# A change to a kernel

A Trainium2 kernel in raw Bass. Each change is traced through the code before it is run; then its result is given, and at the end why.

## The inputs

From the reference program:

~~~python
kernel_name = 'mk_early_fusion_d2_tok_img768_r4_1d703c'
~~~

The reference program's inputs, by name, type and shape:

~~~text
x: float32 [32, 3, 128, 128]
txt: float32 [32, 32, 192]
L0_tok_weight: float32 [192, 3, 16, 16]
L0_tok_move_bias: float32 [3]
L0_attn_Wq: float32 [192, 192]
L0_attn_bq: float32 [192]
L0_attn_Wk: float32 [192, 192]
L0_attn_bk: float32 [192]
L0_attn_Wv: float32 [192, 192]
L0_attn_bv: float32 [192]
L0_attn_Wo: float32 [192, 192]
L0_attn_bo: float32 [192]
L0_ffn_slots: float32 [64, 192]
L0_ffn_scale: float32 [64]
L0_ffn_fc1_weight: float32 [64, 192, 768]
L0_ffn_fc1_bias: float32 [64, 768]
L0_ffn_fc2_weight: float32 [64, 768, 192]
L0_ffn_fc2_bias: float32 [64, 192]
L0_ffn_norm_weight: float32 [192]
L1_attn_Wq: float32 [192, 192]
L1_attn_Wk: float32 [192, 192]
L1_attn_Wv: float32 [192, 192]
L1_ffn_Wr: float32 [192, 8]
L1_ffn_W1: float32 [8, 192, 768]
L1_ffn_b1: float32 [8, 768]
L1_ffn_W2: float32 [8, 768, 192]
L1_ffn_b2: float32 [8, 192]
~~~

## The kernel

This version passes the check below. Parts that the changes do not touch are left out, as marked.

~~~python
from contextlib import ExitStack
import itertools
import numpy as np
import concourse.bass as bass
from concourse import mybir
F32 = mybir.dt.float32
BF16 = mybir.dt.bfloat16
F32R = mybir.dt.float32r
ALU = mybir.AluOpType
ACT = mybir.ActivationFunctionType
AX = mybir.AxisListType
B = 32
T_IMG, T_TXT = 64, 32
T = T_IMG + T_TXT
D = 192
HALF = D // 2
PATCH, CIN = 16, 3
KP = CIN * PATCH * PATCH
KC = KP // 128
NH, DH = 12, 16
HH = NH // 2
HPAD = 32
# ... lines 23 to 27 left out
NS = 64
F = 768
FC = F // 128
GS = 8
NGR = NS // GS
SC = 4
SH = NS // 2
KQ = D // 64
UNIT = 2 * KQ * F
NEARLY = 6
NU = NEARLY + 1
PER = 4
NE = 8
# ... lines 41 to 53 left out
def item(eng, sem, b, per=1):
    eng.wait_ge(sem, b * per + per)
def reused(eng, sem, b, depth, per=1):
    if not isinstance(b, int) or b >= depth:
        eng.wait_ge(sem, b * per - (depth - 1) * per)
def steps(eng, n, stages, unroll=UNROLL, depth=UNROLL):
    last = max(lag for _, lag in stages)
    first = -(-(last + depth) // unroll) * unroll
# ... lines 62 to 66 left out
    with eng.Fori(first // unroll, end) as j:
# ... lines 68 to 70 left out
    for t in range(end * unroll, n + last):
# ... lines 72 to 91 left out
def build(nc, A):
    with ExitStack() as ctx:
# ... lines 94 to 96 left out
        def sb(name, shape, dt=F32):
            return ctx.enter_context(nc.sbuf_tensor(name, shape, dt))
        g.ident = sb("ident", [128, 128])
# ... lines 100 to 117 left out
        g.s_ring = [sem(f"s_ring{i}") for i in range(NU)]
        psum = ctx.enter_context(nc.psum_tensor("psum", [128, 8, 512], F32))
        g.ps = psum
        with ExitStack() as lists:
            def small(name, shape):
                return lists.enter_context(nc.sbuf_tensor(name, shape, F32))
            with ExitStack() as layer0:
# ... lines 125 to 128 left out
                g.slT = small0("slT", [HALF, 2, NS])
                with ExitStack() as weights:
                    def weight(name, shape):
                        return weights.enter_context(nc.sbuf_tensor("a_" + name, shape, F32))
                    g.a0 = dict(wqk=weight("wqk", [HALF + 1, 2, 2 * D]), wv=weight("wv", [HALF + 1, 2, D]),
                                wo=weight("wo", [128, 2, D]), bo=weight("bo", [T, D]), hmask=weight("hmask", [HALF, 2]),
                                sl=weight("sl", [NS, D]), sl_scale=weight("sl_scale", [NS, 1]))
# ... lines 136 to 142 left out
            g.lg = small("t_lg", [T, B, NE])
# ... lines 144 to 172 left out
def expert_weights(nc, g, held):
# ... lines 174 to 185 left out
    g.w_pairs = pairs[:, :, :, :].rearrange("p two k (e d) -> p two k e d", e=NE)
# ... lines 187 to 191 left out
def use_order():
    pairs = [(0, 0)]
    for gr in range(NGR):
        if gr + 1 < NGR:
# ... lines 196 to 200 left out
def load_unit(sp, A, g, u):
    gr, part = ORDER[u]
    src = A["slot_w1"][2 * gr + part] if part < 2 else A["slot_w2"][2 * gr + part - 2]
    sp.dma_start(g.ring[u % NU], src).then_inc(g.s_ring[u % NU], 16)
def load_attention0(sp, A, g):
    w = g.a0
    sp.dma_start(w["sl"][:, :], A["slots"]).then_inc(g.s_slw, 16)
    sp.dma_start(w["sl_scale"][:, :], A["slot_scale"].unsqueeze(1)).then_inc(g.s_slw, 16)
    sp.dma_start(g.nw[:, :], A["norm_w"].unsqueeze(0).broadcast_to([T, D])).then_inc(g.s_slw, 16)
# ... lines 210 to 214 left out
    sp.dma_start(w["bo"][:, :], A["a0_bo"].unsqueeze(0).broadcast_to([T, D])).then_inc(g.s_w0, 16)
    sp.dma_start(w["hmask"][:, :], A["head_mask"]).then_inc(g.s_w0, 16)
def embed(nc, A, g):
    NT = B * T_IMG
    CH = 512
    NCH = NT // CH
    TPC = CH // 128
    SPC = CH // T_IMG
    NRAW = 3
    with ExitStack() as ctx:
        def sem(name):
            return g.phase_sem(name)
        def sb(name, shape, dt=F32):
            return ctx.enter_context(nc.sbuf_tensor(name, shape, dt))
# ... lines 229 to 243 left out
        def _(sp):
# ... lines 245 to 247 left out
            for c in range(NCH):
                if c >= NRAW:
                    sp.wait_ge(s_sign, KC * (c - NRAW + 1))
                sp.dma_start(x_raw[:, c % NRAW, :, :],
                             A["x_patches"][:, :, c * CH:(c + 1) * CH].rearrange("k p n -> p k n")).then_inc(s_x[c], 16)
                if c == 0:
                    sp.dma_start(g.h[T_IMG:T, :, :], A["txt"].rearrange("b t d -> t b d")).then_inc(s_txt, 16)
            sp.dma_start(g.ident[:, :], A["ident"]).then_inc(g.s_const, 16)
            load_attention0(sp, A, g)
        @block.gpsimd
        def _(pool):
            pool.memset(ones[:, :], 1.0 / KP).then_inc(s_ones, 1)
            pool.wait_ge(s_w, 48)
            for c in range(NCH):
                item(pool, s_sign, c, KC)
                tok = x_sign[:, :, c * CH:(c + 1) * CH].rearrange("p k (q j) -> p k q j", j=8)[:, :, :, 0]
                row = x_sign[0:CIN * PATCH, 0, c * CH:(c + 1) * CH].rearrange("p (b i j) -> p b i j", i=8, j=8)
                pool.tensor_scalar(row[:, :, 0, :], row[:, :, 0, :], 0.0, None, ALU.mult).then_inc(s_row, 1)
                item(pool, s_row, c)
                pool.tensor_tensor(tok, tok, keep[:, :].unsqueeze(2).broadcast_to([128, KC, CH // 8]),
                                   ALU.mult).then_inc(s_edge, 1)
        @block.scalar
        def _(act):
# ... lines 271 to 274 left out
            for c in range(NCH):
                act.wait_ge(s_x[c], 16)
                for k in range(KC):
                    act.activation(x_sign[:, k, c * CH:(c + 1) * CH], x_raw[:, c % NRAW, k, :],
# ... lines 279 to 281 left out
        def _(pe):
# ... lines 283 to 288 left out
            with pe.Fori(0, NCH) as c:
                item(pe, s_edge, c)
                for u in range(TPC):
                    pe.wait_ge(s_out, c * (2 * TPC) + 2 * (u + 1))
                    for k in range(KC):
                        mm = pe.matmul(g.ps[:, u, 0:D], x_sign[:, k, bass.ds(c * CH + u * 128, 128)],
# ... lines 295 to 297 left out
        def _(v):
# ... lines 299 to 302 left out
            def scale_tiles(c):
                for u in range(TPC):
                    v.wait_ge(s_tile, c * TPC + u + 1)
                    for i in range(2):
                        b = c * (2 * TPC) + 2 * u + i
                        v.tensor_tensor(g.h[0:T_IMG, bass.ds(b, 1), :],
                                        g.ps[64 * i:64 * i + 64, u, 0:D].unsqueeze(1),
                                        sf[64 * i:64 * i + 64, :].unsqueeze(1), ALU.mult).then_inc(s_out, 1)
# ... lines 311 to 319 left out
def attention0(nc, A, g):
    with ExitStack() as ctx:
        def sem(name):
            return g.phase_sem("a_" + name)
        def sb(name, shape, dt=F32):
            return ctx.enter_context(nc.sbuf_tensor("a_" + name, shape, dt))
# ... lines 326 to 338 left out
        sl_junk = sb("sl_junk", [NS, D])
        sl_n = sb("sl_n", [NS, 4])
# ... lines 341 to 349 left out
        slT_ps = g.ps[0:HALF, 7, 0:2 * NS].rearrange("p (k s) -> p k s", k=2)
# ... lines 351 to 363 left out
        def _(pool):
# ... lines 365 to 368 left out
            def norm_input(b, i):
                reused(pool, s_xTp, b, 2)
                pool.tensor_scalar(xn[:, i % 2, :].unsqueeze(1), g.h[:, bass.ds(b, 1), :], g.rstd[:, bass.ds(b, 1)],
                                   g.nmr[:, bass.ds(b, 1)], ALU.mult, ALU.add).then_inc(s_xn, 1)
            def add_bias(b, i):
                item(pool, s_xn, b)
                hb = g.h[:, bass.ds(b, 1), :]
                pool.tensor_tensor(hb, hb, bo[:, :].unsqueeze(1), ALU.add).then_inc(s_bo, 1)
# ... lines 377 to 421 left out
        def _(v):
            def residual(b, i):
# ... lines 424 to 426 left out
                v.tensor_tensor(hb, bank_out.unsqueeze(1), hb, ALU.add).then_inc(s_res, 1)
# ... lines 428 to 433 left out
            def subtract(b, i):
                item(v, s_mx, b)
                reused(v, s_pTp, b, 2, NG)
                v.tensor_tensor(p[:, i % 2, :, :].rearrange("p (r h) t -> p r h t", r=NG), scores,
                                mx[:, i % 2, :].rearrange("p (r h) -> p r h", r=NG).unsqueeze(3).broadcast_to([T, NG, HG, T]),
                                ALU.subtract).then_inc(s_sub, 1)
            def divide(b, i):
# ... lines 441 to 447 left out
                v.tensor_tensor(packed[:, :, 0:NG, :], turned[:, :, :, 0:DH].rearrange("p r n d -> p n r d"),
                                recip[:, :, :].rearrange("p r n -> p n r").unsqueeze(3).broadcast_to([128, TB, NG, DH]),
# ... lines 450 to 466 left out
        def _(pe):
            pe.wait_ge(g.s_const, 16)
            pe.wait_ge(s_sl, 4)
            for k in range(2):
                mm = pe.transpose(slT_ps[:, k, :], sl[:, k * HALF:(k + 1) * HALF], g.ident[0:NS, 0:NS])
# ... lines 472 to 475 left out
            def transpose_x(b, i):
# ... lines 477 to 479 left out
                for hf in range(2):
                    mm = pe.transpose(bank_x[0:HALF, hf * T:(hf + 1) * T], xn[:, i % 2, hf * HALF:(hf + 1) * HALF],
                                      g.ident[0:T, 0:T])
# ... lines 483 to 503 left out
            def score(b, i):
                item(pe, s_ks, b)
                reused(pe, s_sub, b, 1)
                for hf in range(2):
                    for r in range(NG):
                        rows = slice(HPAD * r, HPAD * r + HPAD)
                        mm = pe.matmul(g.ps[0:T, 3 + r, 2 * hf * T:2 * (hf + 1) * T], qT[rows, i % 2, hf, :],
                                       kT[rows, i % 2, hf, :, :].rearrange("p a t -> p (a t)"), start=True, stop=True,
                                       tile_position=(HPAD * r, 0))
                mm.then_inc(s_sc, 1)
            def turn(b, i, r):
                for j in range(HG):
                    mm = pe.transpose(bank_pT[r][:, j * T:(j + 1) * T], p[:, i % 2, r * HG + j, :], g.ident[0:T, 0:T])
                mm.then_inc(s_pTp, 1)
            def turn_first(b, i):
                item(pe, s_exp, b)
                reused(pe, s_pTs, b, 1, NG)
                turn(b, i, 0)
                turn(b, i, 1)
            def turn_last(b, i):
                pe.wait_ge(s_pTs, b * NG + 1)
                turn(b, i, 2)
            def values(b, i):
                item(pe, s_vs, b)
                item(pe, s_pTs, b, NG)
                reused(pe, s_res, b, 1)
                reused(pe, s_oTs, b, 1)
                for r in range(NG):
                    for j in range(HG):
                        mm = pe.matmul(bank_oT[HPAD * j:HPAD * (j + 1), r, :], vv[:, i, head_at(r, j), :], pT[:, r, j, :],
                                       start=True, stop=True, tile_position=(0, HPAD * j))
                mm.then_inc(s_oTp, 1)
            def output(b, i):
                item(pe, s_oTs, b)
                reused(pe, s_res, b, 1)
                for c in range(2):
                    mm = pe.matmul(bank_out, oT[:, c, :], wo[:, c, :], start=(c == 0), stop=(c == 1))
                mm.then_inc(s_op, 1)
            steps(pe, B, [(values, 4), (score, 2), (transpose_x, 0), (turn_first, 3), (output, 4), (project_q, 1), (turn_last, 3),
                          (project_kv, 1)])
            pe.wait_ge(s_sub, B)
            keep_clock(pe, g, 3)
def soft_moe(nc, A, g):
    with ExitStack() as ctx:
        def sb(name, shape, dt=F32):
            return ctx.enter_context(nc.sbuf_tensor("m_" + name, shape, dt))
        g.yT = sb("yT", [128, KQ, SH, B])
        g.combT = sb("combT", [128, B, T])
        dispatch(nc, A, g)
        g.y2 = sb("y2", [128, B, D])
        slot_ffn(nc, A, g)
        combine(nc, A, g)
def keep_clock(pe, g, n, cols=N_CLOCK):
    pe.wait_ge(g.s_ring[0], 16)
    for _ in range(n):
        pe.matmul(g.ps[:, 3, 0:cols], g.ident[:, :], g.ring[0][:, 0:cols], start=True, stop=True)
def dispatch(nc, A, g):
    NP = B // 2
    CH = 4
    NQ = B // CH
    with ExitStack() as ctx:
        def sem(name):
            return g.phase_sem("d_" + name)
        def sb(name, shape, dt=F32):
            return ctx.enter_context(nc.sbuf_tensor("d_" + name, shape, dt))
        u = sb("u", [T, B, D])
        junk = sb("junk", [T, D])
        xT = sb("xT", [HALF, 2, 2, 2, T])
        lg = sb("lg", [T, B, NS])
# ... lines 573 to 578 stand in the diff
        lg_scale = sb("lg_scale", [T, B])
        ss = sb("ss", [T, B])
        root = sb("root", [T, 2, B])
        t_ms = sb("t_ms", [T, B])
        s_bn = sem("bn")
        (s_neg, s_u, s_sq, s_xTp, s_xTs, s_raw, s_ms, s_root, s_chain, s_scales, s_lg, s_lgT, s_cmx, s_csub, s_cexp,
         s_csum, s_crs, s_c, s_dmx, s_dsub, s_dexp, s_dsum, s_drs, s_d, s_dTp, s_cTp, s_dTs, s_cTs, s_yp, s_ys) = (
             sem(n) for n in ("neg", "u", "sq", "xTp", "xTs", "raw", "ms", "root", "chain", "scales", "lg", "lgT",
                              "cmx", "csub", "cexp", "csum", "crs", "c", "dmx", "dsub", "dexp", "dsum", "drs", "d",
                              "dTp", "cTp", "dTs", "cTs", "yp", "ys"))
        b_x = [g.ps[0:HALF, i, 0:4 * T].rearrange("p (b k t) -> p b k t", b=2, k=2) for i in range(2)]
        raw = g.ps[0:T, 4:8, :].rearrange("p n (b s) -> p (n b) s", s=NS)
        b_lgT = g.ps[0:NS, 0, 0:CH * T].rearrange("p (b t) -> p b t", b=CH)
        b_dT = g.ps[0:T, 1, 0:CH * NS].rearrange("p (b s) -> p b s", b=CH)
        b_cT = g.ps[:, 2, 0:CH * T].rearrange("p (b t) -> p b t", b=CH)
        b_y = g.ps[:, 3, 0:CH * KQ * SH].rearrange("p (b k s) -> p b k s", b=CH, k=KQ)
        block = ctx.enter_context(nc.Block())
        def wide(small, n):
            return small.unsqueeze(2).broadcast_to([small.shape[0], small.shape[1], n])
        def chunk(q):
            return slice(q * CH, (q + 1) * CH)
        @block.vector
        def _(v):
            v.tensor_scalar(neg_mean[:, :], g.lnt[:, 0, :], -0.5, None, ALU.mult).then_inc(s_neg, 1)
            v.tensor_tensor(t_ms[:, :], g.rstd[:, :], g.rstd[:, :], ALU.mult).then_inc(s_chain, 1)
            v.wait_ge(s_chain, 1)
            v.tensor_scalar(t_ms[:, :], t_ms[:, :], -EPS, 1.0 + EPS, ALU.mult, ALU.add).then_inc(s_ms, 1)
            v.wait_ge(s_neg, 1)
            def centre(b, i):
                v.scalar_tensor_tensor(u[:, b, :], g.h[:, b, :], neg_mean[:, b:b + 1], g.nw[:, :],
                                       ALU.add, ALU.mult).then_inc(s_u, 1)
            def spread(b, i):
                if b % 2 == 1:
                    item(v, s_u, b)
                    v.bn_stats(g.stats[:, b, :], u[:, b, :]).then_inc(s_bn, 1)
            few_steps(B, [(centre, 0), (spread, 1)])
            odd = g.stats[:, :, :].rearrange("p (q two) s -> p q two s", two=2)[:, :, 1, :]
            m_a, m_b, var = (g.lnt[:, i, 0:NP] for i in range(1, 4))
            v.wait_ge(s_bn, NP)
            v.tensor_tensor(m_a, odd[:, :, 1], odd[:, :, 1], ALU.mult).then_inc(s_bn, 1)
            v.tensor_tensor(m_b, odd[:, :, 4], odd[:, :, 4], ALU.mult).then_inc(s_bn, 1)
            v.tensor_tensor(var, odd[:, :, 2], odd[:, :, 5], ALU.add).then_inc(s_bn, 1)
            v.wait_ge(s_bn, NP + 3)
            v.tensor_tensor(m_a, m_a, m_b, ALU.add).then_inc(s_bn, 1)
            v.wait_ge(s_bn, NP + 4)
            v.scalar_tensor_tensor(ss[:, :].rearrange("p (q two) -> p q two", two=2)[:, :, 1], m_a, D / 2, var,
                                   ALU.mult, ALU.add).then_inc(s_bn, 1)
            v.wait_ge(s_root, 1)
            v.reciprocal(in_scale[:, :], root[:, 0, :]).then_inc(s_chain, 1)
            v.wait_ge(s_chain, 2)
            v.tensor_tensor(in_scale[:, :], in_scale[:, :], g.rstd[:, :], ALU.mult).then_inc(s_chain, 1)
            v.wait_ge(s_chain, 3)
            v.wait_ge(s_root, 2)
            v.tensor_tensor(ss[:, :], in_scale[:, :], root[:, 1, :], ALU.mult).then_inc(s_chain, 1)
            v.wait_ge(s_chain, 4)
            v.tensor_scalar(ss[:, :], ss[:, :], EPS, None, ALU.max).then_inc(s_chain, 1)
            v.wait_ge(s_chain, 5)
            v.reciprocal(lg_scale[:, :], ss[:, :]).then_inc(s_chain, 1)
            v.wait_ge(s_chain, 6)
            v.tensor_tensor(lg_scale[:, :], lg_scale[:, :], in_scale[:, :], ALU.mult).then_inc(s_scales, 1)
            v.wait_ge(s_scales, 1)
            v.wait_ge(s_raw, NP)
            def logits(q, i):
                v.tensor_tensor(lg[:, chunk(q), :], raw[:, chunk(q), :], wide(lg_scale[:, chunk(q)], NS),
                                ALU.mult).then_inc(s_lg, 1)
                item(v, s_lg, q)
                reused(v, s_csub, q, 2)
                v.tensor_reduce(cs[:, i, 0, :], lg[:, chunk(q), :], AX.X, ALU.max).then_inc(s_cmx, 1)
            def dispatch_max(q, i):
                item(v, s_lgT, q)
                v.tensor_reduce(dsm[:, i, 0, :], b_lgT, AX.X, ALU.max).then_inc(s_dmx, 1)
                item(v, s_dmx, q)
                reused(v, s_dTp, q, 2)
                v.tensor_tensor(dm[:, i, :, :], b_lgT, wide(dsm[:, i, 0, :], T), ALU.subtract).then_inc(s_dsub, 1)
            def combine_sum(q, i):
                item(v, s_cexp, q)
                v.tensor_reduce(cs[:, i, 1, :], lg[:, chunk(q), :], AX.X, ALU.add).then_inc(s_csum, 1)
                item(v, s_csum, q)
                reused(v, s_c, q, 2)
                v.reciprocal(cs[:, i, 2, :], cs[:, i, 1, :]).then_inc(s_crs, 1)
            def dispatch_sum(q, i):
                item(v, s_dexp, q)
                v.tensor_reduce(dsm[:, i, 1, :], dm[:, i, :, :], AX.X, ALU.add).then_inc(s_dsum, 1)
                item(v, s_dsum, q)
                reused(v, s_d, q, 2)
                v.reciprocal(dsm[:, i, 2, :], dsm[:, i, 1, :]).then_inc(s_drs, 1)
            def scale_turned(q, i):
                item(v, s_dTp, q)
                reused(v, s_yp, q, 2)
                v.tensor_tensor(dT[:, i, :, :], b_dT, wide(in_scale[:, chunk(q)], NS), ALU.mult).then_inc(s_dTs, 1)
            few_steps(NQ, [(dispatch_max, 1), (logits, 0), (scale_turned, 2), (dispatch_sum, 1), (combine_sum, 1)])
        @block.gpsimd
        def _(pool):
            def combine_sub(q, i):
                item(pool, s_cmx, q)
                item(pool, s_lgT, q)
                pool.tensor_tensor(lg[:, chunk(q), :], lg[:, chunk(q), :], wide(cs[:, i, 0, :], NS),
# ... lines 676 to 682 stand in the diff
                pool.tensor_tensor(dm[:, i, :, :], dm[:, i, :, :], wide(dsm[:, i, 2, :], T), ALU.mult).then_inc(s_d, 1)
            few_steps(NQ, [(combine_sub, 0), (scale_d, 1), (scale_c, 1)])
        @block.scalar
        def _(act):
            act.wait_ge(s_ms, 1)
            act.activation(root[:, 0, :], t_ms[:, :], ACT.Sqrt).then_inc(s_root, 1)
            def x_copy(q, i):
                item(act, s_xTp, q)
                reused(act, s_raw, q, 2)
                act.activation(xT[:, i % 2, :, :, :], b_x[i % 2], ACT.Copy).then_inc(s_xTs, 1)
            def square(q, i):
                act.wait_ge(s_u, q * 2 + 1)
                act.activation(junk[:, :].unsqueeze(1), u[:, bass.ds(q * 2, 1), :], ACT.Square,
                               accum_out=ss[:, bass.ds(q * 2, 1)]).then_inc(s_sq, 1)
                act.wait_ge(s_sq, q + 1)
            steps(act, NP, [(x_copy, 1), (square, 0)])
            act.wait_ge(s_bn, NP + 5)
            act.activation(root[:, 1, :], ss[:, :], ACT.Sqrt).then_inc(s_root, 1)
            def combine_exp(q, i):
                item(act, s_csub, q)
                act.activation(lg[:, chunk(q), :], lg[:, chunk(q), :], ACT.Exp).then_inc(s_cexp, 1)
            def dispatch_exp(q, i):
                item(act, s_dsub, q)
                act.activation(dm[:, i, :, :], dm[:, i, :, :], ACT.Exp).then_inc(s_dexp, 1)
            def turned_copy(q, i):
                item(act, s_cTp, q)
                act.activation(g.combT[:, chunk(q), :], b_cT, ACT.Copy).then_inc(s_cTs, 1)
            def y_copy(q, i):
                item(act, s_yp, q)
                act.activation(g.yT[:, :, :, chunk(q)].rearrange("p k s b -> p b k s"), b_y,
                               ACT.Copy).then_inc(s_ys, 1)
            few_steps(NQ, [(dispatch_exp, 1), (combine_exp, 1), (turned_copy, 2), (y_copy, 3)])
        @block.tensor
        def _(pe):
            def transpose_x(q, i):
                item(pe, s_u, q, 2)
                reused(pe, s_xTs, q, 2)
                for b in range(2):
                    for k in range(2):
                        mm = pe.transpose(b_x[i % 2][:, b, k, :], u[:, q * 2 + b, k * HALF:(k + 1) * HALF],
                                          g.ident[0:T, 0:T])
                mm.then_inc(s_xTp, 1)
            def products(q, i):
                item(pe, s_xTs, q)
                for b in range(2):
                    for k in range(2):
                        mm = pe.matmul(raw[:, q * 2 + b, :], xT[:, i % 2, b, k, :], g.slT[:, k, :], start=(k == 0), stop=(k == 1))
                mm.then_inc(s_raw, 1)
            def transpose_logits(q, i):
                item(pe, s_lg, q)
                reused(pe, s_dsub, q, 1)
                for b in range(CH):
                    mm = pe.transpose(b_lgT[:, b, :], lg[:, q * CH + b, :],
                                      g.ident[0:T, 0:T])
                mm.then_inc(s_lgT, 1)
            def transpose_weights(q, i):
                item(pe, s_d, q)
                reused(pe, s_dTs, q, 1)
                for b in range(CH):
                    mm = pe.transpose(b_dT[:, b, :], dm[:, i, b, :], g.ident[0:NS, 0:NS])
                mm.then_inc(s_dTp, 1)
# ... lines 744 to 752 stand in the diff
                reused(pe, s_ys, q, 1)
                for b in range(CH):
                    for k in range(KQ):
                        for r in range(2):
                            mm = pe.matmul(b_y[64 * r:64 * r + 64, b, k, :], u[:, q * CH + b, 64 * k:64 * k + 64],
                                           dT[:, i, b, SH * r:SH * (r + 1)], start=True, stop=True,
                                           tile_position=(0, 64 * r))
                mm.then_inc(s_yp, 1)
            def fill(q, i):
                if q < CH:
                    keep_clock(pe, g, 1, N_CLOCK // 2)
            keep_clock(pe, g, 4)
            few_steps(NP, [(transpose_x, 0), (fill, 0), (products, 1)])
            few_steps(NQ, [(transpose_logits, 0), (transpose_weights, 2), (gather, 3)])
def slot_ffn(nc, A, g):
    with ExitStack() as ctx:
        def sem(name):
            return g.phase_sem("f_" + name)
        def sb(name, shape, dt=F32):
            return ctx.enter_context(nc.sbuf_tensor("f_" + name, shape, dt))
        NCK = 2 * FC
        N2 = F // 2
        hid = sb("hid", [128, 2, F])
# ... lines 776 to 782 stand in the diff
        s_y2 = sem("y2")
        s_put = [sem(f"put_{i}") for i in range(2)]
        b_h = [[g.ps[:, 2 * n + r, 0:N2] for r in range(2)] for n in range(2)]
        b_hT = [g.ps[:, 4 + q, :] for q in range(3)]
        b_y = [g.ps[:, 7, r * D:(r + 1) * D] for r in range(2)]
        g.ring.append(g.y2[:, :, :].rearrange("p b d -> p (b d)")[:, 0:UNIT])
        assert ORDER[NU * (NGR * PER // NU) - 1] == (NGR - 1, 1)
# ... lines 790 to 801 stand in the diff
                sp.dma_start(by_group[gr].rearrange("c b r d -> (c b) r d"),
                             y2g[:, gr % 2, :, :]).then_inc(s_put[gr % 2], 16)
            for u in range(NU, NGR * PER):
                gr, part = ORDER[u - NU]
                if part < 2:
                    sp.wait_ge(s_h1, 2 * gr + 2)
                else:
                    sp.wait_ge(s_y2p, 2 * gr + part - 1)
                load_unit(sp, A, g, u)
# ... lines 811 to 822 stand in the diff
        @block.gpsimd
# ... lines 824 to 830 stand in the diff
            def evacuate(gr):
                for n in range(2):
                    act.wait_ge(s_h1, 2 * gr + n + 1)
                    if gr >= 1:
                        act.wait_ge(s_hTp, 3 * gr)
                    act.activation(hid[:, 0, n * N2:(n + 1) * N2], b_h[n][0], ACT.Copy).then_inc(s_hid_a, 1)
            def gelu(gr):
                for q in range(3):
                    act.wait_ge(s_hb, 3 * gr + q + 1)
                    piece = hT[:, gr % 2, 4 * q:4 * q + 4, :]
                    act.activation(piece, piece, ACT.Gelu).then_inc(s_gelu, 1)
            evacuate(0)
            for gr in range(NGR):
                gelu(gr)
                if gr + 1 < NGR:
                    evacuate(gr + 1)
            put_last(act, 1)
            act.wait_ge(s_y2, (NGR + 1) * 16)
        @block.vector
        def _(v):
            def evacuate(gr):
                for n in range(2):
                    v.wait_ge(s_h1, 2 * gr + n + 1)
                    if gr >= 1:
                        v.wait_ge(s_hTp, 3 * gr)
                    v.tensor_copy(hid[:, 1, n * N2:(n + 1) * N2], b_h[n][1]).then_inc(s_hid_v, 1)
            def add_bias(gr):
                for q in range(3):
                    v.wait_ge(s_hTp, 3 * gr + q + 1)
                    if gr >= 2:
                        v.wait_ge(s_y2p, 2 * (gr - 1))
                    v.tensor_tensor(hT[:, gr % 2, 4 * q:4 * q + 4, :].rearrange("p k (c b) -> p k c b", c=SC),
                                    b_hT[q].rearrange("p (k c b) -> p k c b", k=4, c=SC),
                                    b1[:, gr, 4 * q:4 * q + 4, :].unsqueeze(3).broadcast_to([128, 4, SC, B]),
                                    ALU.add).then_inc(s_hb, 1)
            def y_copy(gr):
                v.wait_ge(s_y2p, 2 * gr + 2)
                if gr >= 2:
                    v.wait_ge(s_put[gr % 2], 16 * (gr // 2))
                v.tensor_copy(y2g[:, gr % 2, :, :], g.ps[:, 7, 0:2 * D].rearrange("p (r d) -> p r d", r=2)).then_inc(s_y2s, 1)
            v.wait_ge(s_b1, 16)
            evacuate(0)
            for gr in range(NGR):
                add_bias(gr)
                if gr + 1 < NGR:
                    evacuate(gr + 1)
                y_copy(gr)
        @block.tensor
        def _(pe):
            def landed(gr, part):
                u = TURN[gr, part]
                pe.wait_ge(g.s_ring[u % NU], 16 * (u // NU + 1))
                return g.ring[u % NU]
            def first(gr):
                w1 = [landed(gr, i).rearrange("p (c k f) -> p c k f", c=2, k=KQ) for i in range(2)]
# ... lines 886 to 888 left out
                for n in range(2):
                    for k in range(KQ):
                        for c in range(SC):
                            for r in range(2):
                                rows = slice(64 * r, 64 * r + 64)
                                mm = pe.matmul(b_h[n][r][B * c:B * (c + 1), :], g.yT[rows, k, NGR * c + gr, :],
                                               w1[c // 2][rows, c % 2, k, n * N2:(n + 1) * N2],
                                               start=(k == 0), stop=(k == KQ - 1), tile_position=(64 * r, B * c))
                    mm.then_inc(s_h1, 1)
            def turn(gr):
                pe.wait_ge(s_hid_a, 2 * gr + 2)
                pe.wait_ge(s_hid_v, 2 * gr + 2)
                for q in range(3):
                    if gr >= 1:
                        pe.wait_ge(s_hb, 3 * (gr - 1) + q + 1)
                    for m in range(4):
                        r, k = (4 * q + m) // FC, (4 * q + m) % FC
                        mm = pe.transpose(b_hT[q][:, 128 * m:128 * (m + 1)], hid[:, r, 128 * k:128 * (k + 1)], g.ident[:, :])
                    mm.then_inc(s_hTp, 1)
            def second(gr):
                for r in range(2):
# ... lines 910 to 913 left out
                    for k in range(FC):
                        for c in range(SC):
                            mm = pe.matmul(b_y[r][B * c:B * (c + 1), :], hT[:, gr % 2, FC * r + k, B * c:B * (c + 1)],
                                           w2[:, c, k, :], start=(k == 0), stop=(k == FC - 1), tile_position=(0, B * c))
                    mm.then_inc(s_y2p, 1)
            first(0)
            for gr in range(NGR):
                turn(gr)
                if gr + 1 < NGR:
                    first(gr + 1)
                second(gr)
def combine(nc, A, g):
    NB = 8
    with ExitStack() as ctx:
        def sem(name):
            return g.phase_sem("c_" + name)
        s_mm, s_res, s_st, s_ln = (sem(n) for n in ("mm", "res", "st", "ln"))
        block = ctx.enter_context(nc.Block())
        @block.tensor
        def _(pe):
            for b in range(B):
                if b >= NB:
                    pe.wait_ge(s_res, b - NB + 1)
                pe.matmul(g.ps[0:T, b % NB, 0:D], g.combT[:, b, :], g.y2[:, b, :], start=True, stop=True).then_inc(s_mm, 1)
# ... lines 938 to 951 left out
def attention1(nc, A, g):
    with ExitStack() as ctx:
        def sem(name):
            return g.phase_sem("b_" + name)
        def sb(name, shape, dt=F32):
            return ctx.enter_context(nc.sbuf_tensor("b_" + name, shape, dt))
# ... lines 958 to 975 left out
        s_keep, s_hTp, s_hTs, s_gp, s_gs, s_ones, s_cs = (
            sem(n) for n in ("keep", "hTp", "hTs", "gp", "gs", "ones", "cs"))
# ... lines 978 to 1008 left out
        def _(v):
            def rotate(b, i):
# ... lines 1011 to 1015 left out
                pair = b_qk.rearrange("p (n two) -> p n two", two=2)
                out = rb[:, k, :].rearrange("p (n two) -> p n two", two=2)
# ... lines 1018 to 1032 left out
            def residual(b, i):
# ... lines 1034 to 1037 left out
                v.scalar_tensor_tensor(hn[:, i, :].unsqueeze(1), b_o.unsqueeze(1), sc[:, i, 3:4], g.h[:, bass.ds(b, 1), :],
# ... lines 1039 to 1042 left out
            def gate_copy(b, i):
                item(v, s_gp, b)
                v.tensor_copy(g.lg[:, bass.ds(b, 1), :], b_g.unsqueeze(1)).then_inc(s_gs, 1)
# ... lines 1046 to 1052 left out
        def _(pool):
            pool.memset(ones[:, :], 1.0).then_inc(s_ones, 1)
            def keep(b, i):
                item(pool, s_res, b)
                pool.tensor_copy(g.h[:, bass.ds(b, 1), :], hn[:, i, :].unsqueeze(1)).then_inc(s_keep, 1)
# ... lines 1058 to 1118 left out
        def _(pe):
            def transpose_x(b, i):
                item(pe, s_xn, b)
                reused(pe, s_xTs, b, 1)
                for k in range(2):
                    mm = pe.transpose(b_x[:, k, :], xn[:, i % 2, k * HALF:(k + 1) * HALF], g.ident[0:T, 0:T])
                mm.then_inc(s_xTp, 1)
            def transpose_qk(b, i):
                item(pe, s_rot, b)
                reused(pe, s_rTs, b, 1)
                for m in range(4):
                    mm = pe.transpose(b_rT[:, m, :], ra[:, i % 2, m * HALF:(m + 1) * HALF], g.ident[0:T, 0:T])
                mm.then_inc(s_rTp, 1)
            def transpose_p(b, i):
                item(pe, s_exp, b)
                reused(pe, s_pTs, b, 1)
                pe.transpose(b_pT, p[:, i % 2, :], g.ident[0:T, 0:T]).then_inc(s_pTp, 1)
# ... lines 1136 to 1159 left out
            def turn_h(b, i):
# ... lines 1161 to 1163 left out
                for k in range(2):
                    mm = pe.transpose(b_hT[:, k, :], hn[:, i, k * HALF:(k + 1) * HALF], g.ident[0:T, 0:T])
# ... lines 1166 to 1180 left out
def route(nc, A, g):
    with ExitStack() as ctx:
        def sem(name):
            return g.phase_sem("r1_" + name)
        def sb(name, shape, dt=F32):
            return ctx.enter_context(nc.sbuf_tensor("r1_" + name, shape, dt))
        iota, padrow, before, tokid = g.iota, g.padrow, g.before, g.tokid
# ... lines 1188 to 1240 left out
        def _(pool):
# ... lines 1242 to 1252 left out
            for q in range(NP):
# ... lines 1254 to 1256 left out
                pool.tensor_tensor(info[:, q % 2, :, 1, :], occ, tokid[:, cols].unsqueeze(2).broadcast_to([T, PART, NTILES]),
                                   ALU.mult).then_inc(s_info, 1)
                pool.tensor_tensor(info[:, q % 2, :, 3, :], occ, c_lo[:, q // half, cols].bitcast(F32).unsqueeze(
                    2).broadcast_to([T, PART, NTILES]), ALU.mult).then_inc(s_info, 1)
# ... lines 1261 to 1276 left out
        def _(v):
# ... lines 1278 to 1282 left out
            def wide(x, n):
                return x.unsqueeze(2).broadcast_to([x.shape[0], x.shape[1], n])
            v.wait_ge(g.s_rw, 64)
            v.wait_ge(s_ones, 1)
            link(v.tensor_tensor(g.lg[:, :, :], g.lg[:, :, :], wide(g.rstd[:, :], NE), ALU.mult))
            link(v.tensor_tensor(key[:, :, :], wide(g.nmr[:, :], NE),
                                 g.colsum[:, :].unsqueeze(1).broadcast_to([T, B, NE]), ALU.mult))
            link(v.tensor_tensor(g.lg[:, :, :], g.lg[:, :, :], key[:, :, :], ALU.add))
            experts = iota[0:T, 0:NE].unsqueeze(1).broadcast_to([T, B, NE])
            for k in range(2):
                src = g.lg if k == 0 else lg2
                link(v.tensor_reduce(m[:, k, :], src[:, :, :], AX.X, ALU.max))
                link(v.tensor_tensor(key[:, :, :], src[:, :, :], wide(m[:, k, :], NE), ALU.is_equal))
                link(v.scalar_tensor_tensor(key[:, :, :], key[:, :, :], -float(NE), experts, ALU.mult, ALU.add))
                link(v.tensor_reduce(place[:, 0, :], key[:, :, :], AX.X, ALU.min))
                link(v.tensor_tensor(oh[:, k, :, :], key[:, :, :], wide(place[:, 0, :], NE), ALU.is_equal))
                if k == 0:
                    link(v.scalar_tensor_tensor(lg2[:, :, :], oh[:, 0, :, :], -1e30, g.lg[:, :, :], ALU.mult, ALU.add))
# ... lines 1301 to 1324 left out
            link(v.tensor_tensor(pos[:, :, :], pos[:, :, :], wide(shift, B), ALU.add))
# ... lines 1326 to 1336 left out
            for q in range(NP):
# ... lines 1338 to 1340 left out
                v.tensor_tensor(info[:, q % 2, :, 0, :], iota[0:T, 0:NTILES].unsqueeze(1).broadcast_to([T, PART, NTILES]),
                                wide(flat(tile)[:, cols], NTILES), ALU.is_equal).then_inc(s_occ, 1)
                v.tensor_tensor(ohp[:, q % 2, :, :], iota[0:T, :].unsqueeze(1).broadcast_to([T, PART, 128]),
                                wide(flat(row)[:, cols], 128), ALU.is_equal).then_inc(s_ohp, 1)
                v.wait_ge(s_occ, q + 1)
                v.tensor_tensor(info[:, q % 2, :, 2, :], info[:, q % 2, :, 0, :].bitcast(F32),
                                wide(flat(c_hi)[:, cols].bitcast(F32), NTILES), ALU.mult).then_inc(s_ohp, 1)
            link(v.tensor_tensor(tge[:, :, :], wide(iota[0:T, 0:NTILES], NE),
                                 ctiles.unsqueeze(1).broadcast_to([T, NTILES, NE]), ALU.is_ge))
# ... lines 1350 to 1370 left out
def expert_tiles(nc, A, g):
    with ExitStack() as ctx:
        def sem(name):
            return g.phase_sem("x_" + name)
        def sb(name, shape, dt=F32):
            return ctx.enter_context(nc.sbuf_tensor("x_" + name, shape, dt))
# ... lines 1377 to 1384 left out
        b2 = sb("b2", [128, NE, D])
        ys = sb("ys", [128, 2, D])
        (s_b2, s_mem, s_one, s_lo_v, s_sum, s_xTp, s_xh, s_xl, s_h1, s_r0, s_r1, s_hTp, s_hh, s_hl, s_y, s_ya, s_ys) = (
            sem(n) for n in ("b2", "mem", "one", "lo_v", "sum", "xTp", "xh", "xl", "h1", "r0", "r1", "hTp", "hh", "hl", "y", "ya",
# ... lines 1389 to 1393 left out
        b_y = [g.ps[:, 5 + i, 0:2 * D].rearrange("p (two d) -> p two d", two=2) for i in range(2)]
# ... lines 1395 to 1399 left out
        def _(sp):
            sp.dma_start(b2[:, :, :], A["moe_b2"].unsqueeze(0).broadcast_to([128, NE, D])).then_inc(s_b2, 16)
        @block.gpsimd
        def _(pool):
# ... lines 1404 to 1407 left out
            for t in range(NTILES + 4):
                if t < NTILES:
                    if t >= NX:
                        pool.wait_ge(s_xTp, t - NX + 1)
                    pool.indirect_dma_start(out=xg[:, t % NX, :], out_offset=None, in_=A["xtab"][:, :],
                                            in_offset=bass.IndirectOffsetOnAxis(ap=g.idx[:, t:t + 1], axis=0)
# ... lines 1414 to 1420 left out
                if i >= 0:
# ... lines 1422 to 1424 left out
                    pool.indirect_dma_start(out=A["out"][:, :],
                                            out_offset=bass.IndirectOffsetOnAxis(ap=g.idx[:, i:i + 1], axis=0),
# ... lines 1427 to 1429 left out
        def _(act):
            def x_copy(i, u):
                item(act, s_xTp, i)
                reused(act, s_h1, i, 1, 2)
                act.activation(x_hi[:, :, :], b_x, ACT.Copy).then_inc(s_xh, 1)
            def relu(i, u):
                reused(act, s_hTp, i, 1, 2)
                act.wait_ge(s_h1, i * 2 + 1)
# ... lines 1438 to 1449 left out
        def _(v):
# ... lines 1451 to 1454 left out
            v.wait_ge(s_b2, 16)
# ... lines 1456 to 1460 left out
            def relu(i, u):
                reused(v, s_hTp, i, 1, 2)
                v.wait_ge(s_h1, i * 2 + 2)
# ... lines 1464 to 1469 left out
            def add_bias(i, u):
# ... lines 1471 to 1474 left out
                v.tensor_tensor(ys[:, u % 2, :].unsqueeze(1), b_y[u % 2][:, 0, :].unsqueeze(1), b2[:, bass.ds(e, 1), :],
# ... lines 1476 to 1480 left out
        def _(pe):
# ... lines 1482 to 1491 left out
            def transpose_x(i, u):
# ... lines 1493 to 1497 left out
                for k in range(2):
                    mm = pe.transpose(b_x[:, k, :], xg[:, u, k * 128:(k + 1) * 128], g.ident[:, :])
                mm.then_inc(s_xTp, 1)
            def first(i, u):
                e = expert(u)
                item(pe, s_xl, i)
                terms = ((x_hi, 0, g.w_lo["a"], 128), (x_hi, 0, g.w_hi["a"], 128), (x_lo, 0, g.w_hi["a"], 128),
                         (x_hi, 1, g.w_lo["b"], 128), (x_lo, 1, g.w_hi["b"], 66))
                for n in range(2):
                    for m, (x, k, w, rows) in enumerate(terms):
                        mm = pe.matmul(b_h[n], x[0:rows, k, :], weights(w, rows, e, slice(n * N2, (n + 1) * N2)),
                                       start=(m == 0), stop=(m == len(terms) - 1))
                    mm.then_inc(s_h1, 1)
            def turn(i, u):
                item(pe, s_r0, i)
                item(pe, s_r1, i)
                reused(pe, s_hl, i, 1, 2)
                for n in range(2):
                    for k in range(3):
                        c = 3 * n + k
                        mm = pe.transpose(b_hT[n][:, k, :], hid[:, c * 128:(c + 1) * 128], g.ident[:, :])
                    mm.then_inc(s_hTp, 1)
            def second(i, u):
                if isinstance(i, int) and i == 0:
                    pe.wait_ge(g.s_lo, n_early + len(on_pool))
                    pe.wait_ge(s_lo_v, len(on_vector))
                e = expert(u)
                reused(pe, s_ya, i, 2)
                for k in range(FC):
                    pe.wait_ge(s_hl, i * 2 + k // 3 + 1)
                    pe.matmul(b_y[u % 2], h_hi[:, k, :], g.w_pairs[:, :, k, bass.ds(e, 1), :].rearrange("p two a d -> p two (a d)"),
                              start=(k == 0), stop=False)
                    mm = pe.matmul(b_y[u % 2][:, 1, :], h_lo[:, k, :], g.w_pairs[:, 1, k, bass.ds(e, 1), :].rearrange(
                        "p a d -> p (a d)"), start=False, stop=(k == FC - 1))
                mm.then_inc(s_y, 1)
            steps(pe, NTILES, [(pick, 0), (transpose_x, 0), (second, 2), (turn, 1), (first, 0)])
def lay_out(i):
    a = {k: np.asarray(v) for k, v in i.items()}
    x = a["x"]
    xs = np.zeros_like(x)
    xs[:, :, 1:, 1:] = x[:, :, :-1, :-1]
    n = 128 // PATCH
    xs = xs.reshape(B, CIN, n, PATCH, n, PATCH).transpose(3, 5, 1, 0, 2, 4).reshape(KC, 128, B * n * n)
    w = a["L0_tok_weight"].transpose(2, 3, 1, 0).reshape(KP, D)
    kw = (np.arange(KP) // CIN) % PATCH
    q = {
        "x_patches": xs,
        "txt": a["txt"],
        "tok_w": w,
        "tok_move": np.tile(a["L0_tok_move_bias"], KP // CIN).reshape(KC, 128).T,
        "tok_keep": (kw != 0).astype(np.float32).reshape(KC, 128).T,
        "ident": np.eye(128, dtype=np.float32),
        "head_mask": np.kron(np.ones((HH // 2, 1)), np.kron(np.eye(2), np.ones((DH, 1)))).astype(np.float32),
        "a0_wqk": np.concatenate([np.concatenate([a["L0_attn_Wq"], a["L0_attn_Wk"]], 1),
                                  np.concatenate([a["L0_attn_bq"], a["L0_attn_bk"]])[None]], 0),
        "a0_wv": np.concatenate([a["L0_attn_Wv"], a["L0_attn_bv"][None]], 0),
        "a0_bo": a["L0_attn_bo"],
# ... lines 1555 to 1561 stand in the diff
    q["slot_w2"] = w2.transpose(1, 0, 4, 2, 3, 5).reshape(2 * NGR, 128, UNIT)
    q["slot_b1"] = a["L0_ffn_fc1_bias"].reshape(2, NGR, SC, FC, 128).transpose(4, 1, 0, 3, 2).reshape(128, NS * FC)
    theta = np.float32(10000.0) ** (-2.0 * np.arange(D // 2, dtype=np.float32) / np.float32(D))
    angle = np.arange(T, dtype=np.float32)[:, None] * theta[None, :].astype(np.float32)
    cos, sin = np.cos(angle).astype(np.float32), np.sin(angle).astype(np.float32)
    q["rope_cos"] = np.tile(np.repeat(cos, 2, axis=1), (1, 2))
    q["rope_sin"] = np.tile(sin, (1, 2))
    q["rope_nsin"] = -q["rope_sin"]
    q["causal"] = np.where(np.tril(np.ones((T, T), bool)), 0.0, -1e30).astype(np.float32)
    q["a1_wqkv"] = np.concatenate([a["L1_attn_Wq"], a["L1_attn_Wk"], a["L1_attn_Wv"]], 1)
    q.update({"moe_wr": a["L1_ffn_Wr"], "moe_b1": a["L1_ffn_b1"], "moe_b2": a["L1_ffn_b2"]})
    w1, w2 = a["L1_ffn_W1"].transpose(1, 0, 2).reshape(D, NW1), a["L1_ffn_W2"]
    q["moe_w"] = np.concatenate([w1[:128], np.concatenate([w1[128:], w1[128:]], 0),
                                 w2.reshape(NE, FC, 128, D).transpose(2, 1, 0, 3).reshape(128, NW2)], 1)
    q["iota"] = np.tile(np.arange(128, dtype=np.float32), (128, 1))
    pad = NTOK + np.arange(128, dtype=np.float32)
    q["padrow"] = np.stack([pad, -pad], 1)
    q["before"] = np.triu(np.ones((T, T), np.float32), 1)
    q["tokid"] = (np.arange(T)[:, None] + T * np.arange(B)[None, :]).astype(np.float32)
    wo = np.zeros((2, HG, 2, DH, D), np.float32)
    heads = a["L0_attn_Wo"].reshape(NH, DH, D)
    for r in range(NG):
        for s in range(HG):
            wo[r // 2, s, r % 2] = heads[head_at(r, s)]
    q["a0_wo"] = wo.reshape(2 * 128, D)
    return {k: np.ascontiguousarray(v) for k, v in q.items()}
def declare(nc, arrays):
    A = {k: nc.dram_tensor(f"in_{k}", v.shape, mybir.dt.from_np(v.dtype), kind="ExternalInput").ap()
         for k, v in arrays.items()}
    A["out"] = nc.dram_tensor("out_h", (NTOK + 128, D), F32, kind="ExternalOutput").ap()
    A["ytab"] = nc.dram_tensor("ytab", (NS, B, D), F32, kind="Internal").ap()
    A["xtab"] = nc.dram_tensor("xtab", (NTOK + 128, DX), F32, kind="Internal").ap()
    return A
def kernel(**inputs):
    import concourse.bacc as bacc
    from concourse.bass_utils import run_bass_kernel_spmd as run
    arrays = lay_out(inputs)
    nc = bacc.Bacc("TRN2", target_bir_lowering=False, num_devices=1)
    build(nc, declare(nc, arrays))
    r = run(nc, [{f"in_{k}": v for k, v in arrays.items()}], core_ids=[0])
    return r.results[0]["out_h"][:NTOK].reshape(B, T, D)
~~~

## The check

Each version is built for the chip and then run in the instruction-level simulator with its race detector on. The run must end, and the outputs must be finite and agree with the reference within bounds. A version can fail by a data race, a semaphore race, a deadlock, NaN or inf, wrong values, a read of memory that it has not written, or a refusal by the build. The simulator fills memory that was never written with NaN and refuses most reads of bytes that still belong to an earlier tile.

## Change 1, to the kernel above

~~~diff
--- before.py
+++ after.py
@@ -573,6 +573,7 @@
         dm = sb("dm", [NS, 2, CH, T])
         dT = sb("dT", [T, 2, CH, NS])
         cs = sb("cs", [T, 2, 3, CH])
+        twice = sb("twice", [T, 2, CH, NS, 2])
         dsm = sb("dsm", [NS, 2, 3, CH])
         neg_mean = sb("neg_mean", [T, B])
         in_scale = sb("in_scale", [T, B])
@@ -676,7 +677,9 @@
                                    ALU.subtract).then_inc(s_csub, 1)
             def scale_c(q, i):
                 item(pool, s_crs, q)
-                pool.tensor_tensor(lg[:, chunk(q), :], lg[:, chunk(q), :], wide(cs[:, i, 2, :], NS),
+                reused(pool, s_cTp, q, 2)
+                pool.tensor_tensor(twice[:, i, :, :, :], lg[:, chunk(q), :].unsqueeze(3).broadcast_to([T, CH, NS, 2]),
+                                   wide(cs[:, i, 2, :], NS).unsqueeze(3).broadcast_to([T, CH, NS, 2]),
                                    ALU.mult).then_inc(s_c, 1)
             def scale_d(q, i):
                 item(pool, s_drs, q)
@@ -744,9 +747,7 @@
                 item(pe, s_c, q)
                 reused(pe, s_cTs, q, 1)
                 for b in range(CH):
-                    for r in range(2):
-                        mm = pe.matmul(b_cT[64 * r:64 * r + 64, b, :], lg[:, q * CH + b, :], g.ident[0:T, 0:T],
-                                       start=True, stop=True, tile_position=(0, 64 * r))
+                    mm = pe.transpose(b_cT[:, b, :], twice[:, i, b, :, :].rearrange("p s two -> p (s two)"), g.ident[0:T, 0:T])
                 mm.then_inc(s_cTp, 1)
             def gather(q, i):
                 item(pe, s_dTs, q)
@@ -776,7 +777,7 @@
         hT = sb("hT", [128, 2, NCK, 128])
         b1 = sb("b1", [128, NGR, NCK, SC])
         y2g = sb("y2g", [128, 2, 2, D])
-        b2 = sb("b2", [2 * NS, D])
+        b2 = sb("b2", [128, D])
         s_b2w = sem("b2w")
         s_b1, s_b2, s_h1, s_hid_a, s_hid_v, s_hTp, s_hb, s_gelu, s_y2p, s_y2s = (
             sem(n) for n in ("b1", "b2", "h1", "hid_a", "hid_v", "hTp", "hb", "gelu", "y2p", "y2s"))
@@ -790,12 +791,13 @@
         block = ctx.enter_context(nc.Block())
         def put_last(eng, r):
             eng.wait_ge(s_y2s, NGR)
-            eng.dma_start(g.y2[SH * r + NGR - 1:SH * (r + 1):NGR, :, :], y2g[:, (NGR - 1) % 2, r, :]).then_inc(s_y2, 16)
+            eng.wait_ge(s_b2w, 1)
+            eng.dma_start(g.y2[2 * (SH * r + NGR - 1):2 * SH * (r + 1):2 * NGR, :, :], y2g[:, (NGR - 1) % 2, r, :]).then_inc(s_y2, 16)
         @block.sync
         def _(sp):
             sp.dma_start(b1[:, :, :, :], A["slot_b1"].rearrange("p (g k c) -> p g k c", g=NGR, k=NCK)).then_inc(s_b1, 16)
             load_unit(sp, A, g, NEARLY)
-            sp.dma_start(b2[NS:2 * NS, :], A["fc2_b"]).then_inc(s_b2, 16)
+            sp.dma_start(b2[:, :], A["fc2_b"]).then_inc(s_b2, 16)
             by_group = A["ytab"].rearrange("(g r c) b d -> g c b r d", g=NGR, r=2)
             def put(gr):
                 sp.wait_ge(s_y2s, gr + 1)
@@ -811,12 +813,13 @@
                 if part == PER - 1:
                     put(gr)
             put(NGR - 3)
-            sp.wait_ge(s_h1, 2 * NGR)
+            put(NGR - 2)
+            last = NGR * PER - 1
+            sp.wait_ge(g.s_ring[last % NU], 16 * (last // NU + 1))
+            sp.wait_ge(s_b2w, 1)
             for gr in range(NGR - 1):
-                if gr == NGR - 3:
-                    put(NGR - 2)
                 sp.wait_ge(s_put[gr % 2], 16 * (gr // 2 + 1))
-                sp.dma_start(g.y2[gr:NS:NGR, :, :].rearrange("s b d -> s (b d)"),
+                sp.dma_start(g.y2[2 * gr:2 * NS:2 * NGR, :, :].rearrange("s b d -> s (b d)"),
                              A["ytab"][GS * gr:GS * gr + GS, :, :].rearrange("s b d -> s (b d)")).then_inc(s_y2, 16)
             put_last(sp, 0)
             sp.wait_ge(s_y2, (NGR + 1) * 16)
@@ -824,7 +827,7 @@
         def _(pool):
             pool.wait_ge(s_b2, 16)
             pool.wait_ge(s_h1, 2 * NGR)
-            pool.tensor_copy(g.y2[NS:2 * NS, :, :], b2[NS:2 * NS, :].unsqueeze(1).broadcast_to([NS, B, D])).then_inc(s_b2w, 1)
+            pool.tensor_copy(g.y2[:, :, :], b2[:, :].unsqueeze(1).broadcast_to([128, B, D])).then_inc(s_b2w, 1)
             pool.wait_ge(s_b2w, 1)
         @block.scalar
         def _(act):
@@ -1555,7 +1558,7 @@
     }
     by_place = np.arange(NS).reshape(2, NGR, SC).transpose(0, 2, 1).reshape(NS)
     q.update({"norm_w": a["L0_ffn_norm_weight"], "slots": a["L0_ffn_slots"][by_place],
-              "slot_scale": a["L0_ffn_scale"][by_place], "fc2_b": a["L0_ffn_fc2_bias"][by_place]})
+              "slot_scale": a["L0_ffn_scale"][by_place], "fc2_b": np.repeat(a["L0_ffn_fc2_bias"][by_place], 2, axis=0)})
     w1 = a["L0_ffn_fc1_weight"].reshape(2, NGR, 2, 2, KQ, 64, F)
     q["slot_w1"] = w1.transpose(1, 2, 0, 5, 3, 4, 6).reshape(2 * NGR, 128, UNIT)
     w2 = a["L0_ffn_fc2_weight"].reshape(2, NGR, SC, FC, 128, D)
~~~

### Trace

1. The diff, hunk by hunk.
 - `dispatch` gets `twice`, [96, 2, 4, 64, 2] fp32.
 - `scale_c` (gpsimd) gains `reused(pool, s_cTp, q, 2)` and writes `twice` instead of `lg`.
 - The PE's combine-weight turn becomes one transpose per `b` into `b_cT` (bank 2).
 - `b2` becomes [128, D].
 - `put_last` waits on `s_b2w` and writes rows of doubled index. The b2 load fills 128 rows.
 - The SP tail issues `put(NGR - 2)` early, waits on `s_ring[last % NU]` and `s_b2w`, drops its `s_h1` wait, and writes even rows.
 - The pool copy covers all of `g.y2`.
 - `fc2_b` is repeated by two on the host.

2. Space. `twice` takes 2·4·64·2·4 = 4096 B per partition. The dispatch tensors are u 24576, junk 768, xT 3072, lg 8192, dm 3072, dT 2048, cs 96, dsm 96, and five [T, B] tensors plus root at 896, which makes 42816 B; with `twice` it is 46912. With yT and combT (24576) the sum is 71488. `slot_ffn` runs on the same outer tensors and holds yT and combT 24576, y2 24576, hid 6144, hT 12288, b1 1536, y2g 3072, b2 768, in all 72960. The dispatch phase stays 1472 B below a phase that already fits, so the peak does not move.

3. Operand of `scale_c`. All three operands are [96, 4, 64, 2]: a partition dim and three free dims, the same count as the vector `subtract`. Steps for `lg` are 64, 1, 0; for `cs` 1, 0, 0; `twice` is contiguous. All are fp32 in SBUF, and the engine touches no PSUM. Legal.

4. Who writes `twice` before the PE reads it? `scale_c(q)` writes all 512 elements of slot i and increments `s_c`. The PE does `item(pe, s_c, q)`, so it waits for q+1. The same function reads `dm[:, i, b, :]` from a two-slot tensor, so i is q mod 2 on both sides. No unwritten byte is read.

5. Is a slot of `twice` overwritten while still read? q=0 and q=1 use fresh slots. q=2 waits `s_cTp >= 1`, the turn of q=0; q=7 waits for 6, the turn of q=5. The increment rides on the last transpose, and the Trainium skill's TensorE page states that matmuls complete in program order. Covered.

6. Does the new wait close a cycle? Pool runs `combine_sub(t)`, `scale_d(t-1)`, `scale_c(t-1)`. `scale_c(2)` needs the PE's turn of q=0, at PE step 2 after `transpose_logits(2)`. That needs `s_lg` 3 and `s_dsub` 2, which vector step 2 gives: `dispatch_max(1)`, then `logits(2)`, whose reuse wait is `s_csub >= 1`. None of these needs `scale_c(2)`. In general `scale_c(q)` already waits on `combine_sum(q)`, which the vector queue issues after `scale_turned(q-1)`, and that waits `s_dTp >= q`. The PE gives this only after finishing issue of the turn of q-2. The new wait therefore asks for nothing not already on the path, down to q=7.

7. The transpose. Input [96, 128], identity [96, 96], output [128, 96] in bank 2 at columns 96·b, with the last ending at 384 of 512. The output row is 2s+two, each holding c[s]. `reused(pe, s_cTs, q, 1)` still precedes it, so ScalarE has read bank 2 before the next write. `keep_clock` and `b_y` use bank 3.

8. `lg` no longer receives the scaled weights. Does a reader still expect them? The removed matmul was the printed reader; `combine_sum` reads before the scaling, and no later stage takes that chunk. The change is consistent.

9. Row pairing. `combT` rows 2s and 2s+1 both hold c[s]. `y2` row 2s must be the FFN output and 2s+1 the bias. The loop writes `g.y2[2*gr:128:16]`: gr=0 gives 0, 16, …, 112; gr=6 gives 12, …, 124, eight rows each. Half these indices are gr+8k, the old rows. `put_last` r=0 gives 14, 30, 46, 62; r=1 gives 78, 94, 110, 126, four rows each. All 64 even rows are covered once. The host repeat puts bias s at rows 2s and 2s+1, so odd rows are right and the sum of the pair is unchanged.

10. The pool copy now writes even rows too, which the DMAs also write. What orders them? Every writer waits: SP has `sp.wait_ge(s_b2w, 1)` before its loop and again in `put_last`; ScalarE waits in `put_last`. The increment is on the copy itself, whose completion means the writes landed. Ordered.

11. `g.ring[6]` is the first 4608 columns of `y2`. With the assert, unit 27 is (7, 1), its last use (units 6, 13, 20, 27). The pool waits `s_h1 >= 16`, raised after both halves of `first(7)` have read it. SP lost its direct `s_h1` wait, but `s_b2w` follows the pool's. No ring read or load can meet a y2 write.

12. The new SP waits. last = 31, 31 % 7 = 3, 31 // 7 = 4, so the target is 80. Units 3, 10, 17, 24, 31 give five increments of 16, exactly 80, and reuse waits keep those loads apart. All loads are issued before this tail, so PE can reach `first(7)` and `second(7)`. `s_b2w` needs the b2 load (issued early on SP) and `s_h1` 16, both independent of the tail.

13. `put(6)` moved forward waits `s_y2s >= 7`. `y_copy(6)` needs `s_y2p` 14 and `s_put[0] >= 48`, from puts 0, 2, 4. Which puts come before the tail? The asserted position of (7, 1) fits an order w1(0), w1(1), w2(0), w1(2)…, whose trips up to index 24 end with put(4); then puts 5 and 6 follow. The closing wait at gr=6 is 64, four puts on `s_put[0]`, met. `y_copy(7)` waits `s_put[1] >= 48`, puts 1, 3, 5, also issued. Each put on one semaphore starts only after the previous landed, so no increment mixes. `s_y2` receives 7 + 2 DMAs, 144, as waited.

14. Weighing. The riskiest new access is the full-width pool write over `g.y2`, which shares bytes with the last ring slot and the output DMAs; `pool.wait_ge(s_h1, 2 * NGR)` closes one side and the `s_b2w` waits on SP and ScalarE the other. The host and row permutations agree, the slot wait on `twice` is sound and space holds. The forecast is a pass.

Verdict before the run: it passes the check (chance of passing: 92 in 100).

### Result

The version passed the check. It also gave the right result on a Trainium2 chip.

## Why change 1 passed

A near version failed with a data race:

~~~text
RaceCondition: Single-core race (core 0)
WRITE(m_y2) without proper synchronization with prior op WRITE(m_y2) which is Pool instruction #105, but this WRITE is only synchronized with Pool instructions through #104. The current op is SDMA packets on HWDGE queue of Activation (qActDynamicHW) engines 0,1,2,3 (#0 on engine 0).
Prior Instruction I-3652 :  PL TensorCopy wait:S[f_h1]>=16 out=[dt.float32@m_y2_set:[[6144, 128], [1, 6144]]] in=[dt.float32@f_b2_set:[[192, 128], [0, 32], [1, 192]]]  update:S[f_b2w]++1
[cut]
~~~

From that version to this one:

~~~diff
--- before.py
+++ after.py
@@ -792,4 +792,5 @@
         def put_last(eng, r):
             eng.wait_ge(s_y2s, NGR)
+            eng.wait_ge(s_b2w, 1)
             eng.dma_start(g.y2[2 * (SH * r + NGR - 1):2 * SH * (r + 1):2 * NGR, :, :], y2g[:, (NGR - 1) % 2, r, :]).then_inc(s_y2, 16)
         @block.sync
~~~

The place most easily broken is `g.y2`. The Pool copy used to fill only rows 64 to 127, while the output DMAs wrote rows below 64: ScalarE's `put_last(act, 1)` wrote rows 39, 47, 55 and 63. That disjointness was the protection. Now `pool.tensor_copy(g.y2[:, :, :], ...)` covers all 128 rows and the DMAs overwrite the even ones, so each DMA must follow the copy.

The near version lacks only `eng.wait_ge(s_b2w, 1)` in `put_last`. Its message names both writers: Pool's TensorCopy I-3652, which updates `f_b2w`, and the Activation queue's DMA into `m_y2` (now rows 78, 94, 110, 126), synchronized with Pool only through #104 while the copy is #105. `s_y2s` counts vector copies; it shows that the first products are over, but not that the Pool copy has ended. SP was safe even there, through its own `sp.wait_ge(s_b2w, 1)` ahead of its loop. The increment rides on the copy, and the GPSIMD page says an instruction's completion means its writes have landed.

The copy itself waits `s_h1 >= 16`, so PE has finished reading unit 27, the last in the ring slot that lies in `y2`. The rule, two writers of the same bytes need an order, comes from the message and the check.

The trace in hindsight. Step 10 decided it: it found the new overlap of the even rows and closed it for both issuing engines, and step 14 named this as the riskiest access; the near version's message confirms that the wait on ScalarE is needed. Recounted: even rows 14 to 62 and 78 to 126 in `put_last`, `s_ring[3]` at 80, `s_y2` at 144. Step 13 rests on the left-out body of `use_order`, inferred from the assert, and steps 4 to 6 on the left-out `few_steps`. The pass settles those doubts for the simulator, and the separate chip run gave the right result.

To carry over. When a fill is widened over rows that DMAs also write, list every engine that issues such a DMA to overwrite the fill and check that each is ordered after it, here by a wait on the fill's own completion semaphore; a wait on one queue does not by itself cover another.
